# A change to a kernel

A Trainium2 kernel in raw Bass. Each change is traced through the code before it is run; then its result is given, and at the end why.

## The inputs

From the reference program:

~~~python
kernel_name = 'mk_xattn_ffn_d1_seqx_r8_af38a8'
~~~

The reference program's inputs, by name, type and shape:

~~~text
x: float32 [16, 256, 128]
ctx_1024: float32 [16, 1601, 128]
L0_xattn_q_w: float32 [128, 128]
L0_xattn_q_b: float32 [128]
L0_xattn_k_w: float32 [128, 128]
L0_xattn_k_b: float32 [128]
L0_xattn_v_w: float32 [128, 128]
L0_xattn_v_b: float32 [128]
L0_xattn_o_w: float32 [128, 128]
L0_xattn_o_b: float32 [128]
L0_ffn_router_w: float32 [8, 128]
L0_ffn_w1: float32 [8, 128, 512]
L0_ffn_w2: float32 [8, 512, 128]
~~~

## The kernel

This version passes the check below. Parts that the changes do not touch are left out, as marked.

~~~python
from contextlib import ExitStack
import numpy as np
import concourse.bass as bass
from concourse import mybir
F32 = mybir.dt.float32
F32R = mybir.dt.float32r
BF16 = mybir.dt.bfloat16
I32 = mybir.dt.int32
U32 = mybir.dt.uint32
ALU = mybir.AluOpType
ACT = mybir.ActivationFunctionType
AX = mybir.AxisListType.X
P = 128
BATCHES = 16
TOKENS = 256
CONTEXT = 1601
DIM = 128
HEADS = 16
HD = DIM // HEADS
BLOCK = 64
TILES = TOKENS // P
GROUPS = HEADS // 4
UNITS = GROUPS * TILES
EXPERTS = 8
HIDDEN = 512
ALL = BATCHES * TOKENS
CAPACITY = int(1.25 * ALL * 2 / EXPERTS) + 1
QUEUE = 1344
INIT_P = 64
INIT_R = QUEUE // INIT_P
USED = 1284
ROW = DIM + 2
EPS = 1e-5
MASKED = -1e30
FAR = float(1 << 20)
PARTS = 3
PAIRS = 6
FLAG_ROW = PAIRS * HD
MAX_ROWS = FLAG_ROW + 1
CONST_ROWS = P - FLAG_ROW
MASK_ROW = 64
KEY_TILE = [0, 0, 1, 2]
CHUNKS = [512, 512, USED - 1024]
FC = HIDDEN // P
IDENT, COSQ, SINQ, COSK, SINK = 0, P, P + TOKENS, P + 2 * TOKENS, P + 3 * TOKENS
EXPERT = P + 4 * TOKENS
LIMIT = EXPERT + 8
START = LIMIT + 8
TOK = START + 8
CONSTS = TOK + 2
WQ, WQR, WK, WKR, WV, WO, WR = (n * DIM for n in range(7))
WEIGHTS = WR + EXPERTS
def build(nc, x, ctx_in, weights, col_bias, row_bias, consts, consts16, q_rows, k_rows, w1, w2, out):
    scr_q = nc.dram_tensor("q_scratch", [2, MASK_ROW, HEADS * TOKENS], BF16).ap()
    scr_k = nc.dram_tensor("k_scratch", [2, FLAG_ROW, HEADS * TOKENS], BF16).ap()
    scr_m = nc.dram_tensor("maxima_scratch", [2, 2, 2, 16 * P], BF16).ap()
    queues = nc.dram_tensor("queues", [EXPERTS * QUEUE, ROW], F32).ap()
    es = ExitStack()
    with es:
        def sb(name, shape, dt=F32):
            return es.enter_context(nc.sbuf_tensor(name, shape, dt))
        def two(name, shape, dt=F32):
            return [sb(f"{name}{n}", shape, dt) for n in range(2)]
        def sem(name):
            return es.enter_context(nc.semaphore(name))
        bank = [es.enter_context(nc.psum_tensor(f"bank{n}", [P, 512], F32)) for n in range(8)]
        cst = sb("cst", [P, CONSTS])
        cst16 = sb("cst16", [P, 3 * P], BF16)
        wts = sb("wts", [P, WEIGHTS])
        cbias = sb("cbias", [P, 5])
        rbias = sb("rbias", [P, DIM])
        ident = cst[:, IDENT:IDENT + P]
        ident16, earlier16, ones16 = (cst16[:, n * P:(n + 1) * P] for n in range(3))
        count = sb("count", [P, EXPERTS])
        tok = sb("tok", [P, TILES])
        half_neg = sb("half_neg", [P, TILES])
        xin = two("xin", [P, TILES, DIM])
        cin = two("cin", [P, TILES, DIM])
        xn1 = two("xn1", [P, TILES, DIM])
        stats1 = sb("stats1", [P, TILES, 6])
        mv1 = sb("mv1", [P, TILES, 2])
        var1 = sb("var1", [P, TILES])
        rstd1 = sb("rstd1", [P, TILES])
        xcT = two("xcT", [P, 2 * TOKENS])
        straight = sb("straight", [P, 2, TOKENS])
        turned = sb("turned", [P, 2, TOKENS])
        qk = sb("qk", [P, 2, TOKENS])
        rest = sb("rest", [P, 2, TOKENS])
        parts = sb("parts", [P, PARTS, 2, TOKENS], BF16)
        v_sb = two("v_sb", [P, 3, HEADS, 32])
        maxima = two("maxima", [P, HEADS, TILES])
        max_parts = two("max_parts", [P, 2, 8, TILES], BF16)
        maxT = two("maxT", [2 * 8 * TILES, P], BF16)
        probs = two("probs", [P, 512])
        csb = two("csb", [P, GROUPS, TOKENS])
        recip = two("recip", [P, HEADS])
        ctxn = sb("ctxn", [P, TILES, DIM])
        ctxT = sb("ctxT", [P, TOKENS])
        xres = two("xres", [P, TILES, DIM])
        x1 = two("x1", [P, TILES, DIM])
        stats2 = sb("stats2", [P, TILES, 6])
        mv2 = sb("mv2", [P, TILES, 2])
        var2 = sb("var2", [P, TILES])
        rstd2 = sb("rstd2", [P, TILES])
        rows = two("rows", [P, 2, TILES, ROW])
        base = two("base", [P, TILES, DIM])
        xn2T = sb("xn2T", [P, TOKENS])
# ... lines 108 to 111 left out
        top_index = sb("top_index", [P, TILES, 8], U32)
        chosen = sb("chosen", [P, 2, TILES, EXPERTS])
        both16 = sb("both16", [P, TILES, EXPERTS], BF16)
        place = sb("place", [P, TILES, EXPERTS])
        over = sb("over", [P, TILES, EXPERTS])
        place2 = sb("place2", [P, TILES, EXPERTS])
        picked = sb("picked", [P, 2, TILES, EXPERTS])
        index = two("index", [P, 2 * TILES], I32)
        mask_rows = sb("mask_rows", [P, 3, TOKENS], BF16)
        empty = sb("empty", [INIT_P, INIT_R, ROW])
        xs = two("xs", [P, 11, ROW])
        row_gate = two("row_gate", [P, 11])
        row_token = two("row_token", [P, 11], I32)
# ... lines 125 to 131 left out
        with ExitStack() as packs:
            def pack_buffers(name, shape):
                return [packs.enter_context(nc.sbuf_tensor(f"{name}{n}", shape, BF16)) for n in range(2)]
# ... lines 135 to 138 left out
        S = {}
        for name in """consts_in masks_in pack_rows_in masks_made vbias_mm obias_s x_in c_in init_made init_out dump_out v_ones counted half_set
            stats1_s mv1_s var1_s rstd1_s xn1_s xt_mm xct_s q_mm k_mm roped_q roped_k qk_s part1 rest_s part2 part3
            scr_w packed0 packed1 packed2 packed3 a_mm max_s mparts mt_mm mt_s mscr_w m_packed0 m_packed1 v_mm v_s b_mm prob_s pv_mm csb_s
            ct_mm rec_s norm_s ctxt_mm ctxt_s y_mm xr_in xrb_s x1_s stats2_s mv2_s var2_s rstd2_s xn2_s
            rowcopy_s base_s tok_s base_out0 base_out1 xn2t_mm xn2t_s logit_mm top_s exp_gate gate_s both_s prefix_mm ranked
            router indexed past_dve past_pool past_sp scattered0 scattered1
            xs_in tags_s w_in w_hi w_lo xt2_mm xt_hi xt_lo up_mm silu_s h_hi h_lo down_mm yt_s yt_mm ys_s added0 added1 added2""".split():
            S[name] = sem(name)
        block = es.enter_context(nc.Block())
        def after(eng, name, per, batch, n=None):
            n = per if n is None else n
            if isinstance(batch, int):
                if batch >= BATCHES:
                    batch, n = BATCHES - 1, per
                if batch * per + n <= 0:
                    return
            eng.wait_ge(S[name], batch * per + n)
        def after_same(eng, name, per, par, pair, ahead):
            n = pair + (par + ahead) // 2
            if not isinstance(n, int) or n >= 0:
                eng.wait_ge(S[f"{name}{(par + ahead) % 2}"], n * per + per)
        CONST_LOADS = 5 * 16
        PACK_ROWS = 6 * 16
        ROUTER = 9
        def apart(eng, name):
            eng.sem_inc(S[name], 1)
        def on(batch):
            return not isinstance(batch, int) or 0 <= batch < BATCHES
        FIRST, LOOP, END, LAST = -4, 2, 10, 18
        def steps(eng, body):
            for k in range(FIRST, LOOP):
                body(k, k % 2, k // 2)
            with eng.Fori(0, (END - LOOP) // 2) as n:
                body(n * 2 + LOOP, 0, n + LOOP // 2)
                body(n * 2 + (LOOP + 1), 1, n + LOOP // 2)
            for k in range(END, LAST):
                body(k, k % 2, k // 2)
        EX_LOOP, EX_END = 1, 7
        def experts(eng, body):
            body(0, 0)
            with eng.Fori(0, (EX_END - EX_LOOP) // 2) as n:
                body(n * 2 + EX_LOOP, 1)
                body(n * 2 + (EX_LOOP + 1), 0)
            body(7, 1)
        NCH = len(CHUNKS)
        def chunk_done(eng, name, per, e, c, n=None):
            n = per if n is None else n
            v = (e * NCH + c) * per + n
            if isinstance(e, int) and v <= 0:
                return
            eng.wait_ge(S[name], v)
        def added_all(eng, e):
            for c in range(NCH):
                eng.wait_ge(S[f"added{c}"], e * (16 * len(tiles_of(c))))
        def tiles_of(c):
            return [(4 * c + t, t * P, min(P, CHUNKS[c] - t * P)) for t in range(-(-CHUNKS[c] // P))]
        @block.sync
        def _(sp):
            def load_x(j, par):
                if not on(j):
                    return
                after(sp, "xn1_s", 2, j - 2)
                apart(sp, "past_sp")
                after(sp, "stats1_s", 2, j - 1)
                apart(sp, "past_sp")
                sp.dma_start(xin[par][:], x[j, :, :].rearrange("(t p) c -> p t c", p=P)).then_inc(S["x_in"], 16)
            def load_context(j, par):
                if not on(j):
                    return
                after(sp, "xt_mm", 1, j - 1)
                apart(sp, "past_sp")
                sp.dma_start(cin[par][:], ctx_in[j, 0:TOKENS, :].rearrange("(t p) c -> p t c", p=P)).then_inc(S["c_in"], 16)
            load_x(0, 0)
            load_context(0, 0)
            sp.dma_start(cst[:], consts).then_inc(S["consts_in"], 16)
            sp.dma_start(wts[:], weights).then_inc(S["consts_in"], 16)
            sp.dma_start(cbias[:], col_bias).then_inc(S["consts_in"], 16)
            sp.dma_start(rbias[:], row_bias.unsqueeze(0).to_broadcast([P, DIM])).then_inc(S["consts_in"], 16)
            sp.dma_start(cst16[:], consts16).then_inc(S["consts_in"], 16)
            sp.dma_start(mask_rows[MASK_ROW:P, 0, :], q_rows[MASK_ROW - FLAG_ROW:, :]).then_inc(S["masks_in"], 16)
            sp.dma_start(mask_rows[MASK_ROW:P, 1:3, :], k_rows[MASK_ROW - FLAG_ROW:, :, :]).then_inc(S["masks_in"], 16)
            load_x(1, 1)
            for n in range(2):
                sp.dma_start(scr_q[n, FLAG_ROW:MASK_ROW, :].rearrange("r (h t) -> r h t", h=HEADS),
                             q_rows[0:MASK_ROW - FLAG_ROW, :].unsqueeze(1).to_broadcast(
                                 [MASK_ROW - FLAG_ROW, HEADS, TOKENS])).then_inc(S["pack_rows_in"], 16)
                for v in range(2):
                    sp.dma_start(k_pack[n][FLAG_ROW:MASK_ROW, v, :, :],
                                 k_rows[0:MASK_ROW - FLAG_ROW, v, :].unsqueeze(1).to_broadcast(
                                     [MASK_ROW - FLAG_ROW, HEADS, TOKENS])).then_inc(S["pack_rows_in"], 16)
            def empty_queues(first, last):
                for e in range(first, last):
                    sp.dma_start(queues[e * QUEUE:(e + 1) * QUEUE, :].rearrange("(p r) c -> p r c", p=INIT_P),
                                 empty[:]).then_inc(S["init_out"], 16)
            load_context(1, 1)
            sp.wait_ge(S["init_made"], 2)
            sp.dma_start(out[ALL:ALL + QUEUE, :].rearrange("(p r) c -> p r c", p=INIT_P),
                         empty[:, :, 0:DIM]).then_inc(S["dump_out"], 16)
            empty_queues(0, 2)
            REST_OF_QUEUES = [(2, 4), (4, 6), (6, 7), (7, 8)]
            def parts_out(j, par, s):
# ... lines 241 to 243 left out
                if s == 0:
# ... lines 245 to 249 left out
                    for part, at, times in ((0, 0, 3), (1, 3, 2), (2, 5, 1)):
                        sp.dma_start(to[:, at:at + times, :],
                                     parts[:, part, 0, :].unsqueeze(1).to_broadcast([P, times, TOKENS])
                                     ).then_inc(S["scr_w"], 16)
                else:
                    for at, run in ((0, 3), (3, 2), (5, 1)):
                        sp.dma_start(to[:, at:at + run, :], parts[:, 0:run, 1, :]).then_inc(S["scr_w"], 16)
            def pack(j, par, quarter):
# ... lines 258 to 268 left out
                sp.dma_start(k_pack[par][0:FLAG_ROW, :, hs, :].rearrange("p v h t -> p v (h t)"),
                             scr_k[par, :, cs].unsqueeze(1).to_broadcast([FLAG_ROW, 2, 4 * TOKENS])
                             ).then_inc(S[f"packed{quarter}"], 16)
            def maxima_out(j, par, half):
                if not on(j):
                    return
                after(sp, "mt_s", 2, j, half + 1)
                apart(sp, "past_sp")
                after(sp, f"m_packed{half}", 16, j - 2)
                sp.dma_start(scr_m[par, half].rearrange("s (r q) -> (s r) q", q=P), maxT[half][:]).then_inc(S["mscr_w"], 16)
            def maxima_in(j, par, half):
                if not on(j):
                    return
                after(sp, "mscr_w", 32, j, 16 * half + 16)
                sp.dma_start(q_pack[par][MAX_ROWS:MAX_ROWS + 2, 8 * half:8 * half + 8, :].rearrange("p h t -> p (h t)"),
                             scr_m[par, half]).then_inc(S[f"m_packed{half}"], 16)
            def body(k, par, pair):
                other = 1 - par
                if isinstance(k, int) and k == -2:
                    sp.wait_ge(S["pack_rows_in"], PACK_ROWS)
                pack(k + 1, other, 3)
                parts_out(k + 2, par, 0)
                parts_out(k + 2, par, 1)
                maxima_out(k, par, 1)
                maxima_in(k, par, 1)
                pack(k + 2, par, 0)
                if not (isinstance(k, int) and k == FIRST):
                    if not (isinstance(k, int) and k == FIRST + 1):
                        load_context(k + 4, par)
                    load_x(k + 5, other)
                maxima_out(k + 1, other, 0)
                pack(k + 2, par, 1)
                if on(k - 2):
                    after(sp, "base_s", 1, k - 2)
                    sp.dma_start(out[bass.ds((k - 2) * TOKENS, TOKENS), :].rearrange("(t p) c -> p t c", p=P),
                                 base[par][:]).then_inc(S[f"base_out{par}"], 16)
                maxima_in(k + 1, other, 0)
                if on(k):
                    after(sp, "x1_s", 1, k - 2)
                    apart(sp, "past_sp")
                    after(sp, "xrb_s", 1, k - 1)
                    apart(sp, "past_sp")
                    sp.dma_start(xres[par][:], x[k, :, :].rearrange("(t p) c -> p t c", p=P)).then_inc(S["xr_in"], 16)
                pack(k + 2, par, 2)
                if isinstance(k, int) and -2 <= k < LOOP:
                    empty_queues(*REST_OF_QUEUES[k + 2])
            steps(sp, body)
            def load_expert(e, par):
# ... lines 317 to 324 left out
                sp.dma_start(xs[par][:, 0:10, :],
                             queues[bass.ds(start, 10 * P), :].rearrange("(p t) c -> p t c", t=10)).then_inc(S["xs_in"], 16)
                sp.dma_start(xs[par][0:USED - 10 * P, 10, :],
                             queues[bass.ds(start + 10 * P, USED - 10 * P), :]).then_inc(S["xs_in"], 16)
            def load_weights(e, par):
                if isinstance(e, int) and e >= EXPERTS:
                    return
                if not isinstance(e, int) or e >= 2:
                    sp.wait_ge(S["w_lo"], (e - 1) * 2)
                    apart(sp, "past_sp")
                if not isinstance(e, int) or e >= 1:
                    sp.wait_ge(S["w_hi"], e * 2)
                    apart(sp, "past_sp")
                sp.dma_start(w1raw[par][:], w1[e, :, :]).then_inc(S["w_in"], 16)
                sp.dma_start(w2raw[par][:], w2[e, :, :].rearrange("(c f) h -> f c h", f=P)).then_inc(S["w_in"], 16)
            load_weights(0, 0)
            for n in range(2):
                sp.wait_ge(S[f"scattered{n}"], BATCHES // 2 * 2 * TILES * 16)
            load_expert(0, 0)
            def body2(e, par):
                load_weights(e + 1, 1 - par)
                load_expert(e + 1, 1 - par)
# ... lines 347 to 353 left out
        def _(pe):
            def mm(o, l, r, start=True, stop=True):
                return nc.tensor.matmul(o, l, r, start=start, stop=stop)
            ab, bb, cb = bank[0:2], bank[2:4], bank[4]
            m0, m1, m2 = bank[5:8]
            def readers(k, *waits):
                for name, per, batch, n in (waits if isinstance(k, int) else waits[-1:]):
                    after(pe, name, per, batch, n)
            def in_turn(n, this, before):
                return before[n:] + this[:n]
            def m0_read(k, n):
                readers(k, *in_turn(n, [("v_s", 1, k + 1, 1), ("norm_s", 2, k - 1, 1), ("roped_q", 2, k + 3, 2),
                                        ("ranked", 1, k - 2, 1)],
                                    [("v_s", 1, k, 1), ("norm_s", 2, k - 2, 1), ("roped_q", 2, k + 2, 2),
                                     ("ranked", 1, k - 3, 1)]))
            def m1_read(k, n):
                readers(k, *in_turn(n, [("mt_s", 2, k, 2), ("xct_s", 1, k + 3, 1), ("norm_s", 2, k - 1, 2),
                                        ("mt_s", 2, k + 1, 1), ("ctxt_s", 1, k - 1, 1)],
                                    [("mt_s", 2, k - 1, 2), ("xct_s", 1, k + 2, 1), ("norm_s", 2, k - 2, 2),
                                     ("mt_s", 2, k, 1), ("ctxt_s", 1, k - 2, 1)]))
            def m2_read(k, n):
                readers(k, *in_turn(n, [("xn2t_s", 1, k - 2, 1), ("indexed", 2, k - 2, 2), ("roped_k", 2, k + 3, 2),
                                        ("x1_s", 1, k - 1, 1)],
                                    [("xn2t_s", 1, k - 3, 1), ("indexed", 2, k - 3, 2), ("roped_k", 2, k + 2, 2),
                                     ("x1_s", 1, k - 2, 1)]))
# ... lines 379 to 423 left out
            def values(k, par):
                j = k + 1
                if on(j):
                    m0_read(k, 0)
                    after(pe, "xct_s", 1, j)
                    for a in range(3):
                        last = mm(m0[:, a * P:(a + 1) * P], xcT[1 - par][:, TOKENS + BLOCK * a:TOKENS + BLOCK * a + P],
                                  wts[:, WV:WV + DIM])
                    last.then_inc(S["v_mm"], 1)
            def maxima_across(k, j, half, n):
                if on(j):
                    m1_read(k, n)
                    after(pe, "mparts", 4, j, 2 * half + 2)
                    nc.tensor.transpose(m1[0:32, 0:64].bitcast(BF16),
                                        max_parts[half][:].rearrange("p s h i -> p (s h i)"), ident16
                                        ).then_inc(S["mt_mm"], 1)
            def inputs_across(k, par):
                j = k + 3
                if on(j):
                    m1_read(k, 1)
                    after(pe, "xn1_s", 2, j)
                    after(pe, "c_in", 16, j)
                    for t in range(TILES):
                        nc.tensor.transpose(m1[:, t * P:(t + 1) * P], xn1[1 - par][:, t, :], ident)
                    for t in range(TILES):
                        last = nc.tensor.transpose(m1[:, (2 + t) * P:(3 + t) * P], cin[1 - par][:, t, :], ident)
                    last.then_inc(S["xt_mm"], 1)
            def project(k, par, m, w, wr, cols, name, free, n):
                if on(k + 3):
                    free(k, n)
                    after(pe, "xct_s", 1, k + 3)
                    mm(m[:, 0:TOKENS], wts[:, w:w + DIM], xcT[1 - par][:, cols:cols + TOKENS])
                    mm(m[:, TOKENS:2 * TOKENS], wts[:, wr:wr + DIM], xcT[1 - par][:, cols:cols + TOKENS]
                       ).then_inc(S[name], 1)
            def context_across(k, par, t):
                j = k - 1
                if on(j):
                    (m0_read if t == 0 else m1_read)(k, 1 + t)
                    after(pe, "csb_s", 2, j)
                    for g in range(GROUPS):
                        last = nc.tensor.transpose((m0, m1)[t][:, g * P:(g + 1) * P],
                                                   csb[1 - par][:, g, t * P:(t + 1) * P], ident)
                    last.then_inc(S["ct_mm"], 1)
            def body(k, par, pair):
                if isinstance(k, int) and k == -1:
                    pe.wait_ge(S["obias_s"], 1)
                for u in range(UNITS):
# ... lines 471 to 502 left out
                    if u == 5:
# ... lines 504 to 509 left out
                        if on(k - 2):
# ... lines 511 to 515 left out
                            mm(m0[:, 16:24], ones16, b[:, 0:8], True, False)
                            mm(m0[:, 16:24], ones16, b[:, 8:16], False, True).then_inc(S["prefix_mm"], 1)
                    if u == 6 and on(k - 1):
                        m2_read(k, 3)
# ... lines 520 to 527 left out
            pe.wait_ge(S["consts_in"], CONST_LOADS)
            mm(cb[:, 0:DIM], cbias[:, 4:5].to_broadcast([P, P]), wts[:, WO:WO + DIM]).then_inc(S["vbias_mm"], 1)
            steps(pe, body)
            up, downs, xt, yt = bank[0:4], (bank[4], bank[7]), bank[5], bank[6]
            def rows_across(e, par, c):
                c0 = e * NCH + c
                if c == 0:
                    if isinstance(e, int) and e >= EXPERTS:
                        return
                    pe.wait_ge(S["xs_in"], e * 32 + 32)
                chunk_done(pe, "xt_hi", 1, e, c - 1)
                chunk_done(pe, "xt_lo", 1, e, c - 1)
                for t, col, n in tiles_of(c):
                    last = nc.tensor.transpose(xt[:, col:col + n], xs[par][0:n, t, 0:DIM], ident[0:n, 0:n])
                last.then_inc(S["xt2_mm"], 1)
            def hidden(e, par, c, sp_):
                n = CHUNKS[c]
                chunk_done(pe, "xt_lo", 1, e, c)
                if c == 0:
                    pe.wait_ge(S["w_lo"], 2 * e + 2)
                for f in range(FC):
                    chunk_done(pe, "h_hi", FC, e, c - 1, f + 1)
                    for i, (a, b) in enumerate(((0, 0), (1, 0), (0, 1))):
                        last = mm(up[f][:, 0:n], w1p[par][:, a, f * P:(f + 1) * P], xTp[sp_][:, b, 0:n], i == 0, i == 2)
                    last.then_inc(S["up_mm"], 1)
            def out_of_hidden(e, par, c, sp_):
                n = CHUNKS[c]
                down = downs[sp_]
                chunk_done(pe, "yt_s", 1, e, c - 2)
                for f in range(FC):
                    chunk_done(pe, "h_lo", FC, e, c, f + 1)
                    for i, (a, b) in enumerate(((0, 0), (1, 0), (0, 1))):
                        last = mm(down[:, 0:n], w2p[par][:, a, f, :], hidp[sp_][:, b, f, 0:n],
                                  f == 0 and i == 0, f == FC - 1 and i == 2)
                last.then_inc(S["down_mm"], 1)
            def results_across(e, c, sp_):
                chunk_done(pe, "yt_s", 1, e, c)
                chunk_done(pe, "ys_s", 1, e, c - 1)
                for t, col, n in tiles_of(c):
                    last = nc.tensor.transpose(yt[0:n, (col // P) * DIM:(col // P + 1) * DIM], yT[sp_][:, col:col + n], ident)
                last.then_inc(S["yt_mm"], 1)
# ... lines 569 to 585 left out
            def e_par(par):
                return par * NCH
# ... lines 588 to 595 left out
        def _(act):
            bb, cb = bank[2:4], bank[4]
            m0, m1, m2 = bank[5:8]
            def exponentials(k, par, u):
                if not on(k):
                    return
                after(act, "b_mm", UNITS, k, u + 1)
                after(act, "pv_mm", UNITS, k, u - 1)
                nc.scalar.activation(probs[u % 2][:], bb[u % 2][:], ACT.Exp).then_inc(S["prob_s"], 1)
            def copy_sums(j, par, p):
                if not on(j):
                    return
                after(act, "pv_mm", UNITS, j, 4 * p + 4)
                after(act, "ct_mm", 2, j - 2)
                nc.scalar.copy(csb[par][:, 2 * p:2 * p + 2, :].rearrange("p g t -> p (g t)"), cb[:]).then_inc(S["csb_s"], 1)
            def copy_maxima(j, half):
                if not on(j):
                    return
                after(act, "mt_mm", 2, j, half + 1)
                after(act, "mscr_w", 32, j - 1, 16 * half + 16)
                nc.scalar.copy(maxT[half][:], m1[0:32, 0:64].bitcast(BF16)).then_inc(S["mt_s"], 1)
            def body(k, par, pair):
                copy_maxima(k, 1)
                exponentials(k, par, 0)
                if isinstance(k, int) and k == -1:
                    act.wait_ge(S["v_ones"], 4)
                if on(k + 1):
                    after(act, "v_mm", 1, k + 1)
                    after(act, "pv_mm", UNITS, k - 1)
                    nc.scalar.copy(v_sb[1 - par][:, :, :, 0:HD],
                                   m0[:, 0:3 * P].rearrange("p (a h c) -> p a h c", a=3, c=HD)).then_inc(S["v_s"], 1)
                copy_sums(k - 1, 1 - par, 1)
                exponentials(k, par, 1)
                if on(k + 3):
                    after(act, "xt_mm", 1, k + 3)
                    after(act, "v_mm", 1, k + 1)
                    nc.scalar.copy(xcT[1 - par][:], m1[:]).then_inc(S["xct_s"], 1)
                exponentials(k, par, 2)
                if on(k - 2):
                    after(act, "xn2t_mm", 1, k - 2)
                    after(act, "logit_mm", 1, k - 3)
                    nc.scalar.copy(xn2T[:], m2[:, 0:TOKENS]).then_inc(S["xn2t_s"], 1)
                if on(k - 2):
                    after(act, "xn2_s", 2, k - 2)
                    nc.scalar.copy(rows[par][:, 1, :, 0:DIM], rows[par][:, 0, :, 0:DIM]).then_inc(S["rowcopy_s"], 1)
                exponentials(k, par, 3)
                copy_maxima(k + 1, 0)
                exponentials(k, par, 4)
                copy_sums(k, par, 0)
                if on(k - 2):
                    after(act, "top_s", 1, k - 2)
                    nc.scalar.activation(ediff[:], diff[:], ACT.Exp).then_inc(S["exp_gate"], 1)
                exponentials(k, par, 5)
                if on(k - 1):
                    after(act, "ctxt_mm", 1, k - 1)
                    after(act, "y_mm", 1, k - 2)
                    nc.scalar.copy(ctxT[:], m1[:, 0:TOKENS]).then_inc(S["ctxt_s"], 1)
                exponentials(k, par, 6)
                if on(k + 3):
                    after(act, "qk_s", 1, k + 3)
                    after(act, "scr_w", 96, k + 2)
                    nc.scalar.copy(parts[:, 0, :, :], qk[:]).then_inc(S["part1"], 1)
                exponentials(k, par, 7)
                if on(k + 3):
                    after(act, "rest_s", 1, k + 3)
                    nc.scalar.copy(parts[:, 1, :, :], rest[:]).then_inc(S["part2"], 1)
            steps(act, body)
            up, downs, xt = bank[0:4], (bank[4], bank[7]), bank[5]
            def split_rows(e, c, s):
                if isinstance(e, int) and e >= EXPERTS:
                    return
                chunk_done(act, "xt2_mm", 1, e, c)
                chunk_done(act, "up_mm", FC, e, c - 2)
                nc.scalar.copy(xTp[s][:, 0, 0:CHUNKS[c]], xt[:, 0:CHUNKS[c]]).then_inc(S["xt_hi"], 1)
            def split_weights(e, par):
                if isinstance(e, int) and e >= EXPERTS:
                    return
                act.wait_ge(S["w_in"], 32 * e + 32)
                chunk_done(act, "down_mm", 1, e - 2, NCH - 1)
                nc.scalar.copy(w1p[par][:, 0, :], w1raw[par][:]).then_inc(S["w_hi"], 1)
                nc.scalar.copy(w2p[par][:, 0, :, :], w2raw[par][:]).then_inc(S["w_hi"], 1)
            def copy_results(e, c, s):
                chunk_done(act, "down_mm", 1, e, c)
                chunk_done(act, "yt_mm", 1, e, c - 2)
                nc.scalar.copy(yT[s][:, 0:CHUNKS[c]], downs[s][:, 0:CHUNKS[c]]).then_inc(S["yt_s"], 1)
# ... lines 681 to 709 left out
        def _(dve):
# ... lines 711 to 713 left out
            def maximum(j, par, u):
                if not on(j):
                    return
                hg, i2 = divmod(u, TILES)
                after(dve, "a_mm", UNITS, j, u + 1)
                if u == 0:
                    after(dve, "mparts", 4, j - 2)
                v.reduce_max(maxima[par][:, 4 * hg:4 * hg + 4, i2],
                             ab[u % 2][:].rearrange("p (h c) -> p h c", c=P), AX).then_inc(S["max_s"], 1)
            def maximum_parts(j, par, half, n):
                if not on(j):
                    return
                src = maxima[par][:, 8 * half:8 * half + 8, :]
                if n == 0:
                    after(dve, "max_s", UNITS, j, 4 * half + 4)
                    after(dve, "mt_mm", 2, j - 1, half + 1)
                    v.tensor_scalar(max_parts[half][:, 0, :, :], src, -1.0, None, ALU.mult).then_inc(S["mparts"], 1)
                else:
                    after(dve, "mparts", 4, j, 2 * half + 1)
                    v.scalar_tensor_tensor(max_parts[half][:, 1, :, :], src, -1.0, max_parts[half][:, 0, :, :],
                                           ALU.mult, ALU.subtract).then_inc(S["mparts"], 1)
            def norm1(k, par, n):
                j = k + 4
# ... lines 737 to 750 left out
                elif n == 2:
                    after(dve, "mv1_s", 2, j)
                    after(dve, "rstd1_s", 1, j - 1)
                    v.tensor_scalar(var1[:], mv1[:, :, 1], EPS, None, ALU.add).then_inc(S["var1_s"], 1)
                else:
                    after(dve, "rstd1_s", 1, j)
                    after(dve, "xt_mm", 1, j - 2)
                    for t in range(TILES):
                        v.tensor_scalar(xn1[par][:, t, :], xin[par][:, t, :], mv1[:, t, 0:1], rstd1[:, t:t + 1],
                                        ALU.subtract, ALU.mult).then_inc(S["xn1_s"], 1)
            def norm2(k, par, n):
                j = k - 1
# ... lines 763 to 776 left out
                else:
                    after(dve, "mv2_s", 2, j)
                    after(dve, "rstd2_s", 1, j - 1)
                    v.tensor_scalar(var2[:], mv2[:, :, 1], EPS, None, ALU.add).then_inc(S["var2_s"], 1)
            def normalise_result(k, par, pair, t):
                j = k - 2
                if not on(j):
                    return
                if t == 0:
                    after(dve, "rstd2_s", 1, j)
                    after_same(dve, "scattered", 64, par, pair, -4)
                    after_same(dve, "base_out", 16, par, pair, -4)
                v.tensor_scalar(rows[par][:, 0, t, 0:DIM], x1[par][:, t, :], mv2[:, t, 0:1], rstd2[:, t:t + 1],
                                ALU.subtract, ALU.mult).then_inc(S["xn2_s"], 1)
            def context(k):
                j = k - 1
                if not on(j):
                    return
                sums = [m[:].rearrange("p (h c) -> p h c", c=32) for m in (m0, m1)]
                for t in range(TILES):
                    after(dve, "ct_mm", 2, j, t + 1)
                    if t == 0:
                        after(dve, "norm_s", 2, j - 1)
                    v.reciprocal(recip[t][:], sums[t][:, :, HD]).then_inc(S["rec_s"], 1)
                after(dve, "ctxt_mm", 1, j - 1)
                for t in range(TILES):
                    after(dve, "rec_s", 2, j, t + 1)
                    v.tensor_tensor(ctxn[:, t, :].rearrange("p (h c) -> p h c", c=HD), sums[t][:, :, 0:HD],
                                    recip[t][:].unsqueeze(2).to_broadcast([P, HEADS, HD]), ALU.mult
                                    ).then_inc(S["norm_s"], 1)
            def rope(k, name, mms, m, which, c0, b0, i):
                if not on(k + 3):
                    return
                if i == 0:
                    after(dve, mms, 1, k + 3)
                    after(dve, "qk_s", 1, k + 2)
                v.scalar_tensor_tensor((straight, turned)[i][:, which, :], m[:, i * TOKENS:(i + 1) * TOKENS],
                                       cbias[:, b0 + i:b0 + i + 1], cst[:, c0 + i * TOKENS:c0 + (i + 1) * TOKENS],
                                       ALU.add, ALU.mult).then_inc(S[name], 1)
            def route(k, par, n):
                j = k - 2
                if not on(j):
                    return
                def done(ins):
                    ins.then_inc(S["router"], 1)
                def need(count):
                    after(dve, "router", ROUTER, j, count)
                if n == 0:
                    after(dve, "gate_s", 3, j - 1)
                    apart(dve, "past_dve")
                    after(dve, "logit_mm", 1, j)
                    apart(dve, "past_dve")
                    for t in range(TILES):
                        done(v.max(top[:, t, :], m2[:, t * EXPERTS:(t + 1) * EXPERTS]))
                elif n == 1:
                    need(2)
                    apart(dve, "past_dve")
                    for t in range(TILES):
                        v.max_index(top_index[:, t, :], top[:, t, :], m2[:, t * EXPERTS:(t + 1) * EXPERTS]
                                    ).then_inc(S["indexed"], 1)
                elif n == 2:
                    v.tensor_tensor(diff[:], top[:, :, 1], top[:, :, 0], ALU.subtract).then_inc(S["top_s"], 1)
                    after(dve, "indexed", 2, j)
                    done(v.tensor_tensor(chosen[:],
                                         cst[:, EXPERT:EXPERT + 8].unsqueeze(1).unsqueeze(1).to_broadcast([P, 2, TILES, 8]),
                                         top_index[:, :, 0:2].rearrange("p t s -> p s t").unsqueeze(3).to_broadcast(
                                             [P, 2, TILES, 8]), ALU.is_equal))
                elif n == 3:
                    need(3)
                    after(dve, "prefix_mm", 1, j - 1)
                    v.tensor_tensor(both16[:], chosen[:, 0, :, :], chosen[:, 1, :, :], ALU.add).then_inc(S["both_s"], 1)
                elif n == 4:
                    after(dve, "prefix_mm", 1, j)
                    dve.wait_ge(S["counted"], 1)
                    after(dve, "ranked", 1, j - 1)
                    done(v.tensor_tensor(place[:], m0[:, 0:16].rearrange("p (t e) -> p t e", t=TILES),
                                         count[:].unsqueeze(1).to_broadcast([P, TILES, EXPERTS]), ALU.add))
                    after(dve, "exp_gate", 1, j)
                    done(v.tensor_scalar(gate[:, 0, :], ediff[:], 1.0, None, ALU.add))
                    need(4)
                    done(v.tensor_tensor(over[:], place[:], cst[:, LIMIT:LIMIT + 8].unsqueeze(1).to_broadcast(
                        [P, TILES, EXPERTS]), ALU.is_ge))
                    v.tensor_tensor(count[:], count[:], m0[:, 16:24], ALU.add).then_inc(S["ranked"], 1)
                elif n == 5:
                    need(6)
                    done(v.scalar_tensor_tensor(place2[:], over[:], FAR, place[:], ALU.mult, ALU.add))
                    need(5)
                    done(v.reciprocal(gate[:, 1, :], gate[:, 0, :]))
                elif n == 6:
                    need(7)
                    done(v.tensor_tensor(picked[:], chosen[:], place2[:].unsqueeze(1).to_broadcast(
                        [P, 2, TILES, EXPERTS]), ALU.mult))
                    need(8)
                    v.tensor_copy(rows[par][:, 0, :, DIM], gate[:, 1, :]).then_inc(S["gate_s"], 1)
                    v.tensor_tensor(rows[par][:, 1, :, DIM], gate[:, 1, :], ediff[:], ALU.mult).then_inc(S["gate_s"], 1)
                else:
                    need(9)
                    with nc.allow_low_precision(reason="places are whole numbers below 2**24"):
                        v.reduce_sum(index[par][:], picked[:].rearrange("p s t e -> p (s t) e"), AX
                                     ).then_inc(S["gate_s"], 1)
            def masks(n):
                if n == 0:
                    dve.wait_ge(S["masks_in"], 32)
                for dst, src in ((q_pack[n], 0), (k_pack[n][:, 0], 1), (k_pack[n][:, 1], 2)):
                    v.tensor_copy(dst[MASK_ROW:P], mask_rows[MASK_ROW:P, src, :].unsqueeze(1).to_broadcast(
                        [P - MASK_ROW, HEADS, TOKENS])).then_inc(S["masks_made"], 1)
            def start():
                dve.wait_ge(S["vbias_mm"], 1)
                v.tensor_tensor(rbias[:], rbias[:], cb[:, 0:DIM], ALU.add).then_inc(S["obias_s"], 1)
            def body(k, par, pair):
                other = 1 - par
                maximum(k + 1, other, 1)
                norm1(k, par, 0)
                normalise_result(k, par, pair, 0)
                normalise_result(k, par, pair, 1)
                maximum(k + 1, other, 2)
                norm1(k, par, 1)
                maximum(k + 1, other, 3)
                context(k)
                maximum_parts(k + 1, other, 0, 0)
                norm1(k, par, 2)
                maximum_parts(k + 1, other, 0, 1)
                route(k, par, 0)
                maximum(k + 1, other, 4)
                route(k, par, 1)
                rope(k, "roped_q", "q_mm", m0, 0, COSQ, 0, 0)
                route(k, par, 2)
                rope(k, "roped_q", "q_mm", m0, 0, COSQ, 0, 1)
                route(k, par, 3)
                maximum(k + 1, other, 5)
                norm1(k, par, 3)
                if isinstance(k, int) and k == FIRST:
                    start()
                rope(k, "roped_k", "k_mm", m2, 1, COSK, 2, 0)
                rope(k, "roped_k", "k_mm", m2, 1, COSK, 2, 1)
                if isinstance(k, int) and -3 <= k < -1:
                    masks(k + 3)
                maximum(k + 1, other, 6)
                route(k, par, 4)
                route(k, par, 5)
                route(k, par, 6)
                maximum(k + 1, other, 7)
                route(k, par, 7)
                maximum_parts(k + 1, other, 1, 0)
                if on(k - 1):
                    after(dve, "y_mm", 1, k - 1)
                    after(dve, "xrb_s", 1, k - 1)
                    after(dve, "base_s", 1, k - 3)
                    v.tensor_tensor(x1[other][:].rearrange("p t c -> p (t c)"),
                                    xres[other][:].rearrange("p t c -> p (t c)"), m2[:, 0:TOKENS], ALU.add
                                    ).then_inc(S["x1_s"], 1)
                maximum_parts(k + 1, other, 1, 1)
                norm2(k, par, 0)
                maximum(k + 2, par, 0)
                norm2(k, par, 1)
                norm2(k, par, 2)
            steps(dve, body)
            xt, yt = bank[5], bank[6]
            def rest_of_rows(e, c, s):
                if isinstance(e, int) and e >= EXPERTS:
                    return
                chunk_done(dve, "xt_hi", 1, e, c)
                v.tensor_tensor(xTp[s][:, 1, 0:CHUNKS[c]], xt[:, 0:CHUNKS[c]], xTp[s][:, 0, 0:CHUNKS[c]].bitcast(F32),
                                ALU.subtract).then_inc(S["xt_lo"], 1)
            def rest_of_weights(e, par):
                if isinstance(e, int) and e >= EXPERTS:
                    return
                dve.wait_ge(S["w_hi"], 2 * e + 2)
                v.tensor_tensor(w1p[par][:, 1, :], w1raw[par][:], w1p[par][:, 0, :].bitcast(F32), ALU.subtract
                                ).then_inc(S["w_lo"], 1)
                v.tensor_tensor(w2p[par][:, 1, :, :], w2raw[par][:], w2p[par][:, 0, :, :].bitcast(F32), ALU.subtract
                                ).then_inc(S["w_lo"], 1)
            def weigh_results(e, par, c, s):
# ... lines 950 to 959 left out
                ins = v.tensor_tensor(ys[s][:, 0:m, :], yt[:, 0:m * DIM].rearrange("p (t c) -> p t c", c=DIM),
                                      row_gate[par][:, t0:t0 + m].unsqueeze(2).to_broadcast([P, m, DIM]), ALU.mult)
                for t, col, n in part:
                    i = col // P
                    ins = v.tensor_tensor(ys[s][0:n, i, :], yt[0:n, i * DIM:(i + 1) * DIM],
                                          row_gate[par][0:n, t:t + 1].to_broadcast([n, DIM]), ALU.mult)
                ins.then_inc(S["ys_s"], 1)
            rest_of_weights(0, 0)
# ... lines 968 to 990 left out
            e = EXPERTS - 1
            s = (NCH * EXPERTS - 1) % 2
            weigh_results(e, e % 2, NCH - 2, 1 - s)
            weigh_results(e, e % 2, NCH - 1, s)
        @block.gpsimd
        def _(pool):
            g = nc.gpsimd
            g.memset(half_neg[:], -0.5).then_inc(S["half_set"], 1)
            g.memset(empty[:], 0.0).then_inc(S["init_made"], 1)
            pool.wait_ge(S["init_made"], 1)
            g.iota(empty[:, :, DIM + 1].bitcast(I32), pattern=[[1, INIT_R]], base=ALL, channel_multiplier=INIT_R
                   ).then_inc(S["init_made"], 1)
            pool.wait_ge(S["half_set"], 1)
            def rows_out(k, par):
                j = k - 2
                if not on(j):
                    return
                pool.wait_ge(S["init_out"], 16 * EXPERTS)
                after(pool, "gate_s", 3, j)
                after(pool, "rowcopy_s", 1, j)
                after(pool, "tok_s", 2, j)
                apart(pool, "past_pool")
                for n in range(2 * TILES):
                    g.indirect_dma_start(queues, bass.IndirectOffsetOnAxis(ap=index[par][:, n:n + 1], axis=0),
                                         rows[par][:, n // TILES, n % TILES, :], None,
                                         bounds_check=EXPERTS * QUEUE - 1, oob_is_err=False).then_inc(S[f"scattered{par}"], 16)
            def start():
                for n in range(2):
                    g.memset(v_sb[n][:], 0.0).then_inc(S["v_ones"], 1)
                pool.wait_ge(S["v_ones"], 2)
                for n in range(2):
                    g.memset(v_sb[n][:, :, :, HD:2 * HD], 1.0).then_inc(S["v_ones"], 1)
                pool.wait_ge(S["consts_in"], CONST_LOADS)
                g.tensor_copy(count[:], cst[:, START:START + 8]).then_inc(S["counted"], 1)
                g.tensor_copy(tok[:], cst[:, TOK:TOK + 2]).then_inc(S["half_set"], 1)
                pool.wait_ge(S["half_set"], 2)
            def body(k, par, pair):
                if on(k - 2):
                    j = k - 2
                    after(pool, "xn2_s", 2, j)
                    apart(pool, "past_pool")
                    g.tensor_tensor(base[par][:], x1[par][:], rows[par][:, 0, :, 0:DIM], ALU.add).then_inc(S["base_s"], 1)
                    after(pool, "tok_s", 2, j - 1)
                    apart(pool, "past_pool")
                    g.tensor_copy(rows[par][:, :, :, DIM + 1].bitcast(I32),
                                  tok[:].unsqueeze(1).to_broadcast([P, 2, TILES])).then_inc(S["tok_s"], 1)
                    after(pool, "tok_s", 2, j, 1)
                    apart(pool, "past_pool")
                    g.tensor_scalar(tok[:], tok[:], float(TOKENS), None, ALU.add).then_inc(S["tok_s"], 1)
                if on(k + 4):
                    after(pool, "var1_s", 1, k + 4)
                    after(pool, "xn1_s", 2, k + 3)
                    g.tensor_tensor(rstd1[:], var1[:], half_neg[:], ALU.pow).then_inc(S["rstd1_s"], 1)
                if on(k - 1):
                    after(pool, "xr_in", 16, k - 1)
                    pool.wait_ge(S["obias_s"], 1)
                    g.tensor_tensor(xres[1 - par][:], xres[1 - par][:],
                                    rbias[:].unsqueeze(1).to_broadcast([P, TILES, DIM]), ALU.add
                                    ).then_inc(S["xrb_s"], 1)
                if isinstance(k, int) and k == FIRST:
                    start()
                if on(k + 3):
                    after(pool, "roped_q", 2, k + 3)
                    after(pool, "roped_k", 2, k + 3)
                    after(pool, "part1", 1, k + 2)
                    after(pool, "rest_s", 1, k + 2)
                    g.tensor_tensor(qk[:], straight[:], turned[:], ALU.add).then_inc(S["qk_s"], 1)
                    after(pool, "part1", 1, k + 3)
                    after(pool, "part2", 1, k + 2)
                    g.tensor_tensor(rest[:], qk[:], parts[:, 0, :, :], ALU.subtract).then_inc(S["rest_s"], 1)
                if on(k + 3):
                    after(pool, "part2", 1, k + 3)
                    g.tensor_tensor(parts[:, 2, :, :], rest[:], parts[:, 1, :, :], ALU.subtract).then_inc(S["part3"], 1)
                if on(k - 1):
                    after(pool, "var2_s", 1, k - 1)
                    after(pool, "xn2_s", 2, k - 2)
                    g.tensor_tensor(rstd2[:], var2[:], half_neg[:], ALU.pow).then_inc(S["rstd2_s"], 1)
                rows_out(k, par)
# ... lines 1069 to 1072 left out
            def body2(e, par):
# ... lines 1074 to 1081 left out
                for c in range(NCH):
# ... lines 1083 to 1089 left out
                    for t, col, n in tiles_of(c):
                        g.indirect_dma_start(out, bass.IndirectOffsetOnAxis(
                            ap=row_token[par][0:n, t:t + 1], axis=0),
                            ys[s][0:n, col // P, :], None, compute_op=ALU.add).then_inc(S[f"added{c}"], 16)
            experts(pool, body2)
            added_all(pool, EXPERTS)
def shape_constants():
# ... lines 1097 to 1100 left out
    freqs = (f(1.0) / f(10000.0) ** (np.arange(half, dtype=f) / f(half))).astype(f)
    ang = np.arange(TOKENS, dtype=f)[None, :] * freqs[(np.arange(P) // HEADS) % half][:, None]
    cos, sin = np.cos(ang).astype(f), np.sin(ang).astype(f)
    sin = np.where((np.arange(P) // HEADS < half)[:, None], -sin, sin)
    scale = f(HD ** -0.5)
    c[:, COSQ:COSQ + TOKENS], c[:, SINQ:SINQ + TOKENS] = cos * scale, sin * scale
    c[:, COSK:COSK + TOKENS], c[:, SINK:SINK + TOKENS] = cos, sin
    e = np.arange(EXPERTS)
    c[:, EXPERT:EXPERT + 8] = e
    c[:, LIMIT:LIMIT + 8] = e * QUEUE + CAPACITY
    c[:, START:START + 8] = e * QUEUE
    c[:, TOK:TOK + 2] = np.arange(P)[:, None] + np.arange(TILES) * P
    c16 = np.zeros((P, 3 * P), f)
    c16[:, 0:P] = np.eye(P)
# ... lines 1115 to 1118 left out
    q[0] = t < BLOCK
    q[MASK_ROW - FLAG_ROW:] = (t % BLOCK)[None, :] == np.arange(BLOCK)[:, None]
    k = np.zeros((CONST_ROWS, 2, TOKENS), f)
    k[0] = np.where(t // BLOCK == 1, MASKED, 0)
    k[1:3] = 1
    j, r = np.arange(BLOCK)[:, None], (t % BLOCK)[None, :]
    for odd in range(2):
        under = (t // BLOCK % 2 == odd)[None, :]
        k[MASK_ROW - FLAG_ROW:, odd] = np.where(np.where(under, r <= j, r >= j), 0, MASKED)
    b = mybir.dt.np(BF16)
    return c, c16.astype(b), q.astype(b), k.astype(b)
def kernel(x, ctx_1024, L0_xattn_q_w, L0_xattn_q_b, L0_xattn_k_w, L0_xattn_k_b, L0_xattn_v_w, L0_xattn_v_b,
# ... lines 1131 to 1133 left out
    def by_dim(w, turn):
        a = np.asarray(w).reshape((HEADS, HD) + np.asarray(w).shape[1:])
        if turn:
            a = np.concatenate([a[:, HD // 2:], a[:, :HD // 2]], axis=1)
        a = np.swapaxes(a, 0, 1)
        return a.reshape((DIM,) + a.shape[2:])
    qw, kw = np.asarray(L0_xattn_q_w), np.asarray(L0_xattn_k_w)
    weights = np.concatenate([by_dim(qw, False).T, by_dim(qw, True).T, by_dim(kw, False).T, by_dim(kw, True).T,
                              np.asarray(L0_xattn_v_w).T, np.asarray(L0_xattn_o_w).T,
                              np.asarray(L0_ffn_router_w).T], axis=1)
# ... lines 1144 to 1152 left out
    ins = [nc.dram_tensor(n, a.shape, mybir.dt.from_np(a.dtype), kind="ExternalInput").ap() for n, a in arrays.items()]
    out = nc.dram_tensor("out", [ALL + QUEUE, DIM], F32, kind="ExternalOutput").ap()
# ... lines 1155 to 1158 left out
~~~

## The check

Each version is built for the chip and then run in the instruction-level simulator with its race detector on. The run must end, and the outputs must be finite and agree with the reference within bounds. A version can fail by a data race, a semaphore race, a deadlock, NaN or inf, wrong values, a read of memory that it has not written, or a refusal by the build. The simulator fills memory that was never written with NaN and refuses most reads of bytes that still belong to an earlier tile.

## Change 1, to the kernel above

~~~diff
--- before.py
+++ after.py
@@ -54,7 +54,7 @@
     scr_q = nc.dram_tensor("q_scratch", [2, MASK_ROW, HEADS * TOKENS], BF16).ap()
     scr_k = nc.dram_tensor("k_scratch", [2, FLAG_ROW, HEADS * TOKENS], BF16).ap()
     scr_m = nc.dram_tensor("maxima_scratch", [2, 2, 2, 16 * P], BF16).ap()
-    queues = nc.dram_tensor("queues", [EXPERTS * QUEUE, ROW], F32).ap()
+    queues = nc.dram_tensor("queues", [EXPERTS * QUEUE + P, ROW], F32).ap()
     es = ExitStack()
     with es:
         def sb(name, shape, dt=F32):
@@ -74,6 +74,7 @@
         count = sb("count", [P, EXPERTS])
         tok = sb("tok", [P, TILES])
         half_neg = sb("half_neg", [P, TILES])
+        nowhere = sb("nowhere", [P, 1])
         xin = two("xin", [P, TILES, DIM])
         cin = two("cin", [P, TILES, DIM])
         xn1 = two("xn1", [P, TILES, DIM])
@@ -847,7 +848,7 @@
                     v.tensor_tensor(both16[:], chosen[:, 0, :, :], chosen[:, 1, :, :], ALU.add).then_inc(S["both_s"], 1)
                 elif n == 4:
                     after(dve, "prefix_mm", 1, j)
-                    dve.wait_ge(S["counted"], 1)
+                    dve.wait_ge(S["counted"], 2)
                     after(dve, "ranked", 1, j - 1)
                     done(v.tensor_tensor(place[:], m0[:, 0:16].rearrange("p (t e) -> p t e", t=TILES),
                                          count[:].unsqueeze(1).to_broadcast([P, TILES, EXPERTS]), ALU.add))
@@ -864,8 +865,8 @@
                     done(v.reciprocal(gate[:, 1, :], gate[:, 0, :]))
                 elif n == 6:
                     need(7)
-                    done(v.tensor_tensor(picked[:], chosen[:], place2[:].unsqueeze(1).to_broadcast(
-                        [P, 2, TILES, EXPERTS]), ALU.mult))
+                    done(v.scalar_tensor_tensor(picked[:], place2[:].unsqueeze(1).to_broadcast([P, 2, TILES, EXPERTS]),
+                                                nowhere[:, 0:1], chosen[:], ALU.min, ALU.mult))
                     need(8)
                     v.tensor_copy(rows[par][:, 0, :, DIM], gate[:, 1, :]).then_inc(S["gate_s"], 1)
                     v.tensor_tensor(rows[par][:, 1, :, DIM], gate[:, 1, :], ediff[:], ALU.mult).then_inc(S["gate_s"], 1)
@@ -1012,8 +1013,7 @@
                 apart(pool, "past_pool")
                 for n in range(2 * TILES):
                     g.indirect_dma_start(queues, bass.IndirectOffsetOnAxis(ap=index[par][:, n:n + 1], axis=0),
-                                         rows[par][:, n // TILES, n % TILES, :], None,
-                                         bounds_check=EXPERTS * QUEUE - 1, oob_is_err=False).then_inc(S[f"scattered{par}"], 16)
+                                         rows[par][:, n // TILES, n % TILES, :], None).then_inc(S[f"scattered{par}"], 16)
             def start():
                 for n in range(2):
                     g.memset(v_sb[n][:], 0.0).then_inc(S["v_ones"], 1)
@@ -1022,6 +1022,7 @@
                     g.memset(v_sb[n][:, :, :, HD:2 * HD], 1.0).then_inc(S["v_ones"], 1)
                 pool.wait_ge(S["consts_in"], CONST_LOADS)
                 g.tensor_copy(count[:], cst[:, START:START + 8]).then_inc(S["counted"], 1)
+                g.tensor_scalar(nowhere[:], cst[:, TOK:TOK + 1], float(EXPERTS * QUEUE), None, ALU.add).then_inc(S["counted"], 1)
                 g.tensor_copy(tok[:], cst[:, TOK:TOK + 2]).then_inc(S["half_set"], 1)
                 pool.wait_ge(S["half_set"], 2)
             def body(k, par, pair):
~~~

### Trace

1. The hunks, in order.
- `queues` grows by `P` rows: [8·1344 + 128, 130] = rows 0..10879.
- New SBUF tensor `nowhere`, [128, 1], F32.
- DVE `route` n == 4: the wait on `counted` goes from 1 to 2.
- DVE `route` n == 6: `tensor_tensor` becomes `scalar_tensor_tensor`. It writes `picked`, reads `place2` broadcast to [P, 2, TILES, EXPERTS], pointer scalar `nowhere[:, 0:1]` and `chosen`; ops min, then mult; it still increments `router`.
- Pool `rows_out`: `bounds_check` and `oob_is_err` are removed from the scatter into `queues`; `scattered{par}` is unchanged.
- Pool `start()`: a new `tensor_scalar` writes `nowhere` from `cst[:, TOK:TOK + 1]` and increments `counted`.

2. The `counted` semaphore. In the printed lines it is incremented twice, both in Pool's `start()` at k = FIRST: `g.tensor_copy(count[:], ...)` and `g.tensor_scalar(nowhere[:], ...)`. The only printed wait is `dve.wait_ge(S["counted"], 2)`. Can 2 be reached with one write outstanding? It needs both increments, and each is attached to its own instruction, so no. `route` acts first at k = 2 (j = 0). Pool's `start()` waits on `v_ones`, `consts_in` and `half_set`, none of which depends on DVE reaching k = 2, so no cycle forms.

3. The writer of `nowhere`. The new Pool instruction follows `pool.wait_ge(S["consts_in"], CONST_LOADS)`; 5 · 16 = 80 covers all five loads, `cst` among them. Its neighbours write `count` and `tok`, different tensors, and all three only read `cst`. All operands are SBUF, which GpSimd may touch. `c[:, TOK:TOK + 2] = np.arange(P)[:, None] + np.arange(TILES) * P` puts p in column TOK, so `nowhere[p]` = 10752 + p, exact in fp32. DVE reads it at n == 6, behind the wait at n == 4 in the same `body` (`route(k, par, 4)`, 5, 6 in sequence; the Vector queue is strict FIFO). It is written once. The first read is covered.

4. The value of `index`. `place2` = `over`·2^20 + `place`.
- Expert 0, place 5, not over: min(5, 10752 + p) = 5.
- Expert 7, last kept place: `LIMIT` = 7·1344 + 1281 = 10689, so 10688 < 10752 and it passes unchanged. `CAPACITY` = int(1280) + 1 = 1281 agrees.
- An overflowing token: place2 ≥ 1048576, so the min gives 10752 + p.

Multiplying by the one-hot `chosen` and summing over e leaves one term. The largest index is 10879, the last row of the enlarged `queues`. Without `bounds_check`, every index is still in range.

5. Duplicates and overlap in the dump rows. Within one scatter, partition p goes either to its own queue place or to row 10752 + p, so indices stay unique inside a DMA. Across DMAs this is different. `for n in range(2 * TILES)` issues four scatters with no wait between them. If partition p overflows in two of them, for example tiles 0 and 1 of one batch, both write row 10752 + p. Batches j and j+1 use `scattered0` and `scattered1`, and the only printed wait between batches is `after_same(dve, "scattered", 64, par, pair, -4)`, which orders j behind j−2. The Trainium skill, "DMA: Bandwidth & Descriptors", states that two DMAs through the same queue are not ordered. So an unordered write pair exists if two overflows share a partition. This depends on the routing. The mean load is 8192 / 8 = 1024 against a limit of 1281, and the input values are not printed. The fault is possible, not certain. Nothing printed reads these rows: `load_expert` reads `start` .. `start + USED`. The line that sets `start` is left out; the rows filled by `empty_queues` and the scatters lie below 10752.

6. Unwritten DRAM. `empty_queues` writes `queues[e * QUEUE:(e + 1) * QUEUE, :]` for e = 0..7, rows 0..10751. Rows 10752..10879 are never initialised. The scatter is a plain copy with no `compute_op`, so it does not read its destination, and the printed loads stay within 1284 rows of a queue. No NaN enters from there.

7. The operands of the new DVE instruction: engine and memory. `picked`, `place2`, `chosen` and `nowhere` are all SBUF and all start at partition 0. The start-partition comparison that the compiler back end makes for `scalar_tensor_tensor` (NCC_IBIR297) is therefore met. The `tensor_scalar` that writes `nowhere` gives fp32, a legal pointer-scalar dtype. `need(7)` waits for `place2`: the counts are two `max` (2), `chosen` (3), `place` (4), `gate[:, 0]` (5), `over` (6), `place2` (7). The new instruction is increment 9 after the reciprocal at 8, and `need(9)` guards the `reduce_sum`. Order and counts hold.

8. The operands of the new DVE instruction: shape. `place2[:].unsqueeze(1).to_broadcast([P, 2, TILES, EXPERTS])` has a partition dim and three free dims with steps 0, 8, 1 and counts 2, 2, 8. `picked[:]` and `chosen[:]` are [128, 2, 2, 8], contiguous, also written with three free dims. Does this instruction have room for three? The Trainium skill, "DVE: scalar operands, raw-bit mode, write accounting and state across instructions", notes that the `s3s3d3_tt` layout, which holds three 3-D patterns, carries no immediates. A two-tensor instruction with three 3-D patterns has thus used the space where a scalar would go. `scalar_tensor_tensor` needs two tensor streams, a destination and a scalar, so its patterns must be smaller than those of the `tensor_tensor` it replaces.

The kernel's other uses fit this: `rope` passes [128, 256], `route` n == 5 passes [128, 2, 8], and `maximum_parts` passes [128, 8, 2], two free dims at most. Here the operands are handed over with three. The broadcast could be folded to steps 0, 1 with counts 2, 16, since t and e are contiguous, but the changed line has no `rearrange` that does so. The Trainium skill does not say whether such dims are folded before encoding, nor does it print the exact limit of this layout. As written, the line asks for three free dims plus a pointer scalar in one instruction.

9. Space. `nowhere` adds 4 bytes per partition and `queues` adds 128 · 520 bytes of DRAM. The SBUF total cannot be formed, as lines 108–111, 125–131 and 135–138 are left out.

10. Weighing. Semaphores, first writes, index range and values close at steps 2, 3, 4 and 6. Two suspicions remain. The unordered writes to rows 10752 + p need overflow in the data and would be met late in a run. The three-free-dim operands of `scalar_tensor_tensor` are met when DVE's `route(k, par, 6)` is first emitted, before any simulation and on every schedule, so they rank first. The inference at step 8 rests on the layout's lack of room, not on a stated limit; if the dims are folded, a pass is the likely alternative, with the scatter lacking `bounds_check` closed by the min against `nowhere`. The forecast is a refusal by the build.

Verdict before the run: the build refuses it (chance of passing: 33 in 100).

### Result

The version failed with a data race.

~~~text
RaceCondition: Single-core race (core 0)
WRITE(queues) without proper synchronization with prior op WRITE(queues) that updates scattered0 to 496, but this WRITE only waited on scattered0 >= 448. Both are SDMA packets (numbered per (queue, engine) ring, over the whole run, in the order their producers registered them): prior is packet #58 on SWDGE queue 0 (qPoolDynamic) engine 9; current is packet #60 on SWDGE queue 0 (qPoolDynamic) engine 9: same ring (engine 9), but no packet from #58 up to (not including) #60 carries DMB or WB, and a bit on the later packet itself orders nothing before it. Remedy: DMB or WB on the earlier packet (o [cut]
Prior Instruction I-8228 :  PL DMACopy out=[dt.float32@queues_set:[[130, 10880], [1, 130]]] in=[dt.float32@rows0_set+260:[[520, 128], [1, 130]], dt.int32@index0_set+2:[[4, 128], [1, 1]], R[Pool_last_index_8226]] queue=qPoolDynamic mode=Copy oob_is_err=True cce_op=AluOpType.bypass single_packet=False ant_dge_precooked=False  update:S[scattered0]+=16
Current Instruction I-8248 :  PL DMACopy out=[dt.float32@queues_set:[[130, 10880], [1, 130]]] in=[dt.float32@rows1_set:[[520, 128], [1, 130]], dt.int32@index1_set:[[4, 128], [1, 1]], R[Pool_last_index_8246]] queue=qPoolDynamic mode=Copy oob_is_err=True cce_op=AluOpType.bypass single_packet=False ant_dge_precooked=False  update:S[scattered1]+=16
~~~

## Trying a fix

Step 5 found this. I-8228 (`index0`+2, `scattered0` to 496 = 7·64 + 48) is the third scatter of j = 14; I-8248 (`index1`) is the first of j = 15. The known wait is 448. A repair must order every scatter pair, within and across batches.

~~~diff
--- before.py
+++ after.py
@@ -1003,5 +1003,5 @@
                    ).then_inc(S["init_made"], 1)
             pool.wait_ge(S["half_set"], 1)
-            def rows_out(k, par):
+            def rows_out(k, par, pair):
                 j = k - 2
                 if not on(j):
@@ -1012,5 +1012,10 @@
                 after(pool, "tok_s", 2, j)
                 apart(pool, "past_pool")
+                after_same(pool, "scattered", 64, par, pair, -3)
+                apart(pool, "past_pool")
                 for n in range(2 * TILES):
+                    if n > 0:
+                        pool.wait_ge(S[f"scattered{par}"], (pair - 1) * 64 + 16 * n)
+                        apart(pool, "past_pool")
                     g.indirect_dma_start(queues, bass.IndirectOffsetOnAxis(ap=index[par][:, n:n + 1], axis=0),
                                          rows[par][:, n // TILES, n % TILES, :], None).then_inc(S[f"scattered{par}"], 16)
@@ -1067,5 +1072,5 @@
                     after(pool, "xn2_s", 2, k - 2)
                     g.tensor_tensor(rstd2[:], var2[:], half_neg[:], ALU.pow).then_inc(S["rstd2_s"], 1)
-                rows_out(k, par)
+                rows_out(k, par, pair)
             steps(pool, body)
             for n in range(2):
~~~

Batch j is number `pair - 1` of its parity. With -3, `after_same` asks the other parity for 64·(`pair` - 1) or 64·`pair`, all of batch j - 1; then 16·n more of its own parity precede scatter n. Each shared dump row thus has one writer at a time. The DMAs wait on nothing later from Pool, so no cycle forms. The risk is four more register-held waits per body; values should stay those of the bounded scatter. Chance of passing: 87 in 100.

The patched version passed the check.

The patched version passed the check; it was not run on a chip. It cures the fault but adds more order than needed: scatters to distinct kept places wait too, so the overlap of scatters, within a batch and across batches, is given up. The first try's "A repair must order every scatter pair" is false: only writes that can share a row need order, and separate dump rows would need none. The added `apart` calls were not tested alone.

## Why change 1 failed

Within one ring a later packet's write comes after an earlier packet's read, but is not ordered after an earlier write; the message names such a pair of writes in one ring. Before the change `bounds_check` with `oob_is_err=False` dropped every index of at least `FAR`, so no two scatters wrote one row.

On a chip (not run) either write could land last, but no printed line is seen to read the dump rows (the line that sets `start` in `load_expert` is left out), so likely only the checker objects.

The trace in hindsight. Step 5 found the mechanism but parked it: "The fault is possible, not certain." It rightly said that this depends on the routing, but set only the mean load of 1024 against the limit of 1281, which says nothing of an uneven split. One full expert sends later tokens into 128 shared rows.

Step 8 led the forecast astray: from "its patterns must be smaller than those of the `tensor_tensor` it replaces" it took the three free dims as written to be too many, though it had itself noted that the broadcast could be folded to counts 2, 16. That `s3s3d3_tt` has no immediates gives no exact limit for `scalar_tensor_tensor`. Step 10 then ranked this guess as met "on every schedule", above a race traced in printed lines, and named a pass as the alternative. The build accepted the line, as the run reached batch 15, and the patched version, which keeps the line, passed.

Step 5's "the scatters lie below 10752" is false for overflowing tokens, which write rows 10752..10879. The counts in steps 2, 4 and 7 hold.

To carry over. When dropped out-of-bounds scatter indices are redirected to real dump rows, check that no two scatters in flight can name the same row, across tiles, choices and batches, since one queue does not order them. Rank such a traced write pair above a build limit that is only inferred.
